# A change to a kernel

A Trainium2 kernel in raw Bass. Each change is traced through the code before it is run; then its result is given, and at the end why.

## The inputs

The reference program's inputs, by name, type and shape:

~~~text
x: float32 [2, 64, 64, 128]
L0_conv_w_qkv: float32 [128, 384]
L0_conv_b_qkv: float32 [384]
L0_conv_rpb: float32 [4, 13, 13]
L0_conv_w_proj: float32 [128, 128]
L0_conv_b_proj: float32 [128]
L1_attn_W: float32 [384, 128]
L1_attn_b: float32 [384]
L1_ffn_W: float32 [128, 128]
L1_ffn_V: float32 [128, 128]
L1_ffn_gamma: float32 [128]
L1_ffn_beta: float32 [128]
~~~

## The kernel

This version passes the check below. Parts that the changes do not touch are left out, as marked.

~~~python
import concourse.bass as bass
from concourse import mybir
from contextlib import ExitStack
def neighborhood_attention_linear_attention_rnn_kernel(
    nc: bass.Bass,
    x: bass.AP,
    w_qkv: bass.AP,
    b_qkv: bass.AP,
    rpb: bass.AP,
    w_proj: bass.AP,
    b_proj: bass.AP,
    attn_w: bass.AP,
# ... lines 13 to 22 left out
):
# ... lines 24 to 29 left out
    B, H, W, C = 2, 64, 64, 128
    NH, K = 4, 7
    HD = C // NH
    SCALE = HD ** -0.5
    PAD = K // 2
    HP, WP = H + 2 * PAD, W + 2 * PAD
    T = H * W
    NT = B * T // 128
    QR, QC = 4, 8
    Q = QR * QC
    KR, KC = QR + K - 1, QC + K - 1
    KEYS = KR * KC
    MAIN = 124
    REST = 20
    FIRST = KEYS - REST
    NEW = MAIN - FIRST
    NB = W // QC
    GBL = 128 // Q
    SB = H // QR
    ST = QR * W // 128
    HC = HD + 1
    VC = NH * HC
    GN_EPS, LN_EPS, BN_EPS, DEN_EPS = 1e-5, 1e-5, 1e-5, 1e-6
    G = 512
# ... lines 54 to 56 left out
    TG = G // 128
# ... lines 58 to 69 left out
    def wait(e, s, value):
        if not isinstance(value, int) or value > 0:
            e.wait_ge(s, value)
    with ExitStack() as whole:
# ... lines 74 to 77 left out
        def sem(name):
            return whole.enter_context(nc.semaphore(name))
        v_windows = nc.dram_tensor("v_windows", (B, NB + 2, HP, KC * VC), f32, kind="Internal").ap()
        t_map = nc.dram_tensor("t_map", (B * T, C), f32, kind="Internal").ap()
        rpb_pad = nc.dram_tensor("rpb_pad", (NH, 2 * K - 1, KC + QC - 1), f32, kind="Internal").ap()
        sb = tensors(whole)
        res = sb("res", [128, NT, C])
        ident = sb("ident", [128, 128])
# ... lines 86 to 113 left out
        def layernorm_vector(dve, norm, part):
# ... lines 115 to 122 left out
            nc.vector.tensor_tensor(diff, diff, diff, ALU.mult).then_inc(step, 1)
            nc.vector.tensor_scalar(var, var, 1.0 / C, LN_EPS, ALU.mult, ALU.add).then_inc(step, 1)
            nc.vector.tensor_scalar(mean, mean, 0.5, None, ALU.mult).then_inc(step, 1)
            dve.wait_ge(step, before + 6)
            nc.vector.scalar_tensor_tensor(out=var, in0=diff, scalar=0.25, in1=var,
                                           op0=ALU.mult, op1=ALU.add).then_inc(step, 1)
            dve.wait_ge(ln_root[norm], part + 1)
            nc.vector.reciprocal(rstd, std).then_inc(step, 1)
            dve.wait_ge(step, before + 8)
            nc.vector.scalar_tensor_tensor(out=ln_diff[:, t], in0=mean, scalar=-1.0, in1=rstd,
                                           op0=ALU.mult, op1=ALU.mult).then_inc(step, 1)
        def layernorm_scalar(act, norm, part):
            t = (EARLY, LATE)[part]
            act.wait_ge(ln_step[norm], part * LN_STEPS + 7)
            nc.scalar.activation(ln_std[:, t], ln_var[:, t], ACT.Sqrt).then_inc(ln_root[norm], 1)
        with ExitStack() as layer0:
            sb = tensors(layer0)
            q_map = sb("q_map", [128, NB, B * H, QC])
            k_map = sb("k_map", [128, B, HP, WP])
# ... lines 142 to 148 stand in the diff
            v_stored = [[sem(f"v_stored{b}{i}") for i in range(4)] for b in range(B)]
            v_border_set = sem("v_border_set")
            v_cleared = sem("v_cleared")
            bp_in = sem("bp_in")
            wp_in = sem("wp_in")
            def store_values(sp, g):
                b, s, r = g // GB, g % VT, PAD + g % GB * GR
                for src, j, c, n in ((v_tok[0::2, s, :, :], 1, PAD, TG),
                                     (v_tok[1::2, s, :, :], 1, PAD + TG, TG),
                                     (v_tok[1::2, s, TG - PAD:TG, :], 2, 0, PAD),
                                     (v_tok[0::2, s, 0:PAD, :], 0, KC - PAD, PAD)):
                    to = v_windows[b, j, r, :]
                    sp.dma_start(bass.AP(to.tensor, to.offset + c * VC,
                                         [[KC * VC, GR], [HP * KC * VC, NB], [1, n * VC]]),
                                 src.rearrange("p t c -> p (t c)")).then_inc(v_stored[b][s], 16)
            with ExitStack() as stage:
# ... lines 165 to 183 left out
                toeplitz = sb("toeplitz", [128, NH, KEYS])
# ... lines 185 to 214 left out
                GN_STEPS = 10
                FOLDS = 4
                with nc.Block() as block:
                    @block.sync
                    def _(sp):
                        sp.dma_start(ident[:], identity).then_inc(ident_in, 16)
                        for g in range(NG):
                            sp.dma_start(res[:, g * TG:(g + 1) * TG, :], x_tok[:, g * TG:(g + 1) * TG, :])\
                                .then_inc(x_in[g], 16)
                        sp.wait_ge(zero_set, 1)
                        n = PAD * VC
                        for b in range(B):
                            for r in (0, HP - PAD):
                                edge = v_windows[b, 1, r, :]
                                sp.dma_start(bass.AP(edge.tensor, edge.offset,
                                                     [[HP * KC * VC, NB], [n, KC], [1, n]]),
                                             zeros[0:NB * KC, :]).then_inc(v_border_set, 16)
                            for j, c in ((1, 0), (NB, KC - PAD)):
                                sp.dma_start(v_windows[b, j, PAD:PAD + H, c * VC:(c + PAD) * VC], zeros[0:H, :])\
                                    .then_inc(v_border_set, 16)
                        sp.dma_start(bias_tab[:, :, :, 0, :], window_mask).then_inc(mask_in, 16)
                        sp.dma_start(weights1[:, 0:3, :], attn_w.rearrange("(m p) c -> p m c", p=128))\
                            .then_inc(weights1_in, 16)
                        sp.dma_start(weights1[:, 3, :], ffn_w).then_inc(weights1_in, 16)
                        sp.dma_start(weights1[:, 4, :], ffn_v).then_inc(weights1_in, 16)
                        sp.dma_start(attn_bqk[:, 0:1], column(attn_b[0:C])).then_inc(weights1_in, 16)
                        sp.dma_start(attn_bqk[:, 1:2], column(attn_b[C:2 * C])).then_inc(weights1_in, 16)
                        sp.dma_start(attn_bv[:], row(attn_b[2 * C:3 * C]).partition_broadcast(128))\
                            .then_inc(weights1_in, 16)
                        sp.dma_start(tri[:], causal).then_inc(weights1_in, 16)
                        sp.dma_start(gamma_c[:], column(gamma)).then_inc(weights1_in, 16)
                        sp.dma_start(beta_c[:], column(beta)).then_inc(weights1_in, 16)
                        sp.dma_start(wp[:], w_proj).then_inc(wp_in, 16)
                        for g in range(NG - 1):
                            sp.wait_ge(v_out, g + 1)
                            store_values(sp, g)
                    @block.gpsimd
                    def _(pool):
# ... lines 253 to 260 left out
                        pool.dma_start(rpb_pad.rearrange("h a b -> (h a) b"),
                                       zeros[0:NH * (2 * K - 1), 0:KC + QC - 1]).then_inc(rpb_zeroed, 16)
                        nc.gpsimd.memset(v_tok[:], 1.0).then_inc(ones_set, 1)
                        for b in range(B):
                            for edge in (slice(0, PAD), slice(HP - PAD, HP)):
                                nc.gpsimd.memset(k_map[:, b, edge, :], 0.0).then_inc(k_border_set, 1)
                            for edge in (slice(0, PAD), slice(WP - PAD, WP)):
                                nc.gpsimd.memset(k_map[:, b, PAD:PAD + H, edge], 0.0).then_inc(k_border_set, 1)
                        nc.gpsimd.memset(v_rest[:], 0.0).then_inc(v_cleared, 1)
                        pool.wait_ge(rpb_zeroed, 16)
                        pool.dma_start(rpb_pad[:, :, QC - PAD - 1:QC - PAD - 1 + 2 * K - 1], rpb)\
                            .then_inc(rpb_placed, 16)
                        pool.wait_ge(rpb_placed, 16)
                        for i in range(QR):
                            for j in range(QC):
                                at = i * QC + j
                                pool.dma_start(
                                    toeplitz[at:at + 1, :, :].rearrange("p h (a b) -> p h a b", a=KR),
                                    rpb_pad[:, PAD - i:PAD - i + KR, QC - 1 - j:QC - 1 - j + KC].unsqueeze(0))\
                                    .then_inc(toeplitz_in, 16)
                        pool.wait_ge(toeplitz_in, 16 * Q)
                        for g in range(1, GBL):
                            pool.dma_start(toeplitz[g * Q:(g + 1) * Q], toeplitz[0:Q]).then_inc(toeplitz_spread, 16)
                        pool.wait_ge(mask_in, 16)
                        pool.wait_ge(toeplitz_spread, 16 * (GBL - 1))
                        for r in range(3):
                            for c in range(2):
                                nc.gpsimd.tensor_tensor(bias_tab[:, r, c, 1:NH],
                                                        bias_tab[:, r, c, 0:1].broadcast_to([128, NH - 1, KEYS]),
                                                        toeplitz[:, 1:NH], ALU.add).then_inc(bias_built, 1)
# ... lines 291 to 296 left out
                    def _(pe):
                        def turn(g):
                            pe.wait_ge(x_in[g], 16)
                            if g >= 2:
                                pe.wait_ge(xt_ready, g - 1)
                            to = ps_t[g % 2][:].rearrange("p (i n) -> p n i", i=TG)
                            for i in range(TG):
                                last = nc.tensor.transpose(to[:, i * 128 // TG:(i + 1) * 128 // TG, :],
                                                           res[:, g * TG + i, :], ident[:])
                            last.then_inc(transposed, 1)
# ... lines 307 to 323 left out
                        def project(g):
                            b, s = g // GB, g % 2
                            if g % GB == 0:
                                pe.wait_ge(folded, b * FOLDS + 1)
                            pe.wait_ge(xt_ready, g + 1)
                            cols = x_t[:, g * G:(g + 1) * G]
                            if g > 0:
                                pe.wait_ge(q_out, g)
                            nc.tensor.matmul(in_order(ps_q), wn[:, b, 0:C], cols, start=True, stop=True).then_inc(qk_mm, 1)
                            if g > 0:
                                pe.wait_ge(k_out, g)
                            nc.tensor.matmul(in_order(ps_k), wn[:, b, C:2 * C], cols, start=True, stop=True).then_inc(qk_mm, 1)
                            if g >= 2:
                                pe.wait_ge(v_out, g - 1)
                            for i in range(TG):
                                last = nc.tensor.matmul(ps_v[s][:, i, :], cols[:, i * 128:(i + 1) * 128],
                                                        wn[:, b, 2 * C:3 * C], start=True, stop=True)
                            last.then_inc(v_mm, 1)
                        def turn_weights():
                            pe.wait_ge(weights1_in, 16 * 9)
                            pe.wait_ge(xt_ready, NG)
                            for m in range(5):
                                last = nc.tensor.transpose(ps_t[m // 4][:, m % 4 * 128:(m % 4 + 1) * 128],
                                                           weights1[:, m, :], ident[:])
                            last.then_inc(weights1_turned, 1)
                        pe.wait_ge(ident_in, 16)
                        for g in range(NG):
                            turn(g)
# ... lines 352 to 354 left out
                        for g in range(NG):
                            project(g)
# ... lines 357 to 363 left out
                    def _(act):
# ... lines 365 to 371 left out
                        def queries(g):
# ... lines 373 to 376 left out
                            nc.scalar.activation(q_map[:, :, g * GR:(g + 1) * GR, :].rearrange("p j h c -> p h j c"),
                                                 ps_q[:].rearrange("p (h j c) -> p h j c", j=NB, c=QC), ACT.Identity,
                                                 bias=bqk_n[:, b, 0:1], scale=SCALE).then_inc(q_out, 1)
                        def keys(g):
                            b, r = g // GB, PAD + g % GB * GR
                            act.wait_ge(qk_mm, g * 2 + 2)
                            nc.scalar.activation(k_map[:, b, r:r + GR, PAD:PAD + W],
                                                 ps_k[:].rearrange("p (h w) -> p h w", w=W), ACT.Identity,
                                                 bias=bqk_n[:, b, 1:2]).then_inc(k_out, 1)
                        def copy_weights():
                            act.wait_ge(weights1_turned, 1)
                            nc.scalar.activation(weights1_t[:, 0:4, :].rearrange("p m c -> p (m c)"), ps_t[0][:],
                                                 ACT.Copy)
                            nc.scalar.activation(weights1_t[:, 4, :], ps_t[1][:, 0:128], ACT.Copy)\
# ... lines 391 to 396 left out
                        for g in range(NG):
                            if g == 4:
                                root(1)
                                nc.scalar.preload_act_table(ACT.Exp)
# ... lines 401 to 405 left out
                    def _(dve):
# ... lines 407 to 409 left out
                        def moments_of(b):
                            dve.wait_ge(gn_stats, (b + 1) * GB)
                            at, one = b * GN_STEPS, slice(b, b + 1)
                            nc.vector.bn_aggr(moments[:, b, :], gstats[:, b * GB:(b + 1) * GB, :]
                                              .rearrange("p g s -> p (g s)")).then_inc(gn_step, 1)
                            dve.wait_ge(gn_step, at + 1)
                            nc.vector.tensor_tensor(gsq[:, one], moments[:, b, 0:1], moments[:, b, 0:1], ALU.mult)\
                                .then_inc(gn_step, 1)
                            dve.wait_ge(gn_step, at + 2)
                            nc.vector.tensor_tensor(moments[:, b, 1:2], moments[:, b, 1:2], gsq[:, one], ALU.add)\
                                .then_inc(gn_step, 1)
                        def scales(b):
                            at, one = b * GN_STEPS, slice(b, b + 1)
                            dve.wait_ge(gn_group, b + 1)
                            nc.vector.tensor_copy(group[:, b, :], ps_g[:, 0:2]).then_inc(gn_step, 1)
                            dve.wait_ge(gn_step, at + 4)
                            nc.vector.tensor_tensor(gstd[:, one], group[:, b, 0:1], group[:, b, 0:1], ALU.mult)\
# ... lines 427 to 429 left out
                            dve.wait_ge(gn_step, at + 6)
# ... lines 431 to 434 left out
                            dve.wait_ge(gn_step, at + 8)
                            nc.vector.scalar_tensor_tensor(out=gshift[:, one], in0=group[:, b, 0:1], scalar=-1.0,
                                                           in1=gscale[:, one], op0=ALU.mult, op1=ALU.mult)\
                                .then_inc(gn_step, 1)
                            dve.wait_ge(weights_in, 16 * 5)
                            nc.vector.tensor_scalar(wn[:, b, :], wqkv[:], gscale[:, one], None, ALU.mult)\
                                .then_inc(folded, 1)
                            dve.wait_ge(gn_step, at + 9)
                            nc.vector.tensor_copy(gshift_cols[:, b, :], gshift[:, one].broadcast_to([128, 128]))\
                                .then_inc(gn_step, 1)
                        def biases(b):
# ... lines 446 to 449 left out
                            nc.vector.tensor_scalar(bqk_n[:, b, 0:1], bqk_n[:, b, 0:1], SCALE, None, ALU.mult)\
                                .then_inc(folded, 1)
                        def values(g):
# ... lines 453 to 456 left out
                            nc.vector.tensor_tensor(
                                v_tok[:, s].rearrange("p t (h c) -> p t h c", c=HC)[:, :, :, 0:HD],
                                ps_v[g % 2][:].rearrange("p t (h c) -> p t h c", c=HD),
                                bv_n[:, b, :].rearrange("p (h c) -> p h c", c=HD).unsqueeze(1)
                                .broadcast_to([128, TG, NH, HD]), ALU.add).then_inc(v_out, 1)
# ... lines 462 to 473 left out
                        for g in range(NG):
                            values(g)
                            if g == 2:
                                scales(1)
                            if g == 5:
                                biases(1)
                                dve.wait_ge(folded, 2 * FOLDS)
            with ExitStack() as stage:
                sb = tensors(stage)
                pb = banks(stage)
                STRIPS = B * SB
                SC = 2 * NH
                probs = sb("probs", [128, 2, 2, NH, KEYS])
                probs_rest = sb("probs_rest", [128, 2, 2, NH * REST])
                negmax = sb("negmax", [128, 2, 2, NH])
# ... lines 489 to 494 stand in the diff
                ps_s = [pb(f"ps_s{i}", [128, 512]) for i in range(NH)]
                ps_key = [pb(f"ps_key{i}", [128, NH, 128]) for i in range(2)]
# ... lines 497 to 508 stand in the diff
                inverted = sem("inverted")
                normalised = sem("normalised")
                o_turned = sem("o_turned")
                o_out = sem("o_out")
                v_in = [sem(f"v_in{i}") for i in range(VS)]
                projected = sem("projected")
                added = sem("added")
                bias_added = sem("bias_added")
                measured = sem("measured")
                def out_w(g):
                    return ps_o[:, g * VC:(g + 1) * VC]
                def out_p(i):
                    return ps_s[i][:, OC:OC + C]
# ... lines 522 to 537 stand in the diff
                            b, r, s = n // SB, n % SB, n % VS
                            if n >= VS:
                                sp.wait_ge(weighed, n - VS + 1)
                            win = v_windows[b, 1, r * QR, :]
                            sp.dma_start(v_main[:, s], bass.AP(win.tensor, win.offset,
                                                               [[VC, 128], [HP * KC * VC, NB], [1, VC]]))\
                                .then_inc(v_in[s], 16)
                            for h in range(NH):
                                sp.dma_start(v_rest[h * REST + NEW:(h + 1) * REST, s, :, h * HC:(h + 1) * HC],
# ... lines 547 to 552 stand in the diff
                            if n % SB == 0:
                                for s in range(VT):
                                    sp.wait_ge(v_stored[n // SB][s], 64 * (GB // VT))
                            load_values(n)
                            if n == 0:
# ... lines 558 to 567 stand in the diff
                                    for h in range(NH):
# ... lines 569 to 644 stand in the diff
                            r = n % SB
                            rows = 0 if r == 0 else 2 if r == SB - 1 else 1
                            for g in range(2):
                                for h in range(NH):
                                    nc.vector.tensor_tensor_reduce(
# ... lines 650 to 656 stand in the diff
                        def normalise(m):
                            dve.wait_ge(weighed, m + 1)
                            for g in range(2):
                                nc.vector.reciprocal(
                                    inverse[:, g, :],
# ... lines 662 to 672 stand in the diff
                            for i in range(ST):
                                last = nc.vector.tensor_tensor(res[:, m * ST + i, :], out_p(i), res[:, m * ST + i, :],
                                                               ALU.add)
                            last.then_inc(added, 1)
                        def measure(m):
# ... lines 678 to 683 stand in the diff
                            if n >= 5:
                                residual(n - 5)
                            if n < STRIPS:
                                bias(n)
                            if 1 <= n <= STRIPS:
                                main_out(n - 1)
                            if 2 <= n <= STRIPS + 1:
                                normalise(n - 2)
                            if n >= 5:
                                measure(n - 5)
                            if n == STRIPS + 2:
                                dve.wait_ge(measured, EARLY.stop)
                                layernorm_vector(dve, 0, 0)
                    @block.scalar
# ... lines 698 to 711 stand in the diff
                                .then_inc(rest_out, 1)
                        def strip_out(m):
                            act.wait_ge(o_turned, m + 1)
                            nc.scalar.activation(
# ... lines 716 to 721 stand in the diff
                                exponential(n, 1, range(NH // 2))
                            if 1 <= n <= STRIPS:
                                main_out(n - 1)
                            if n < STRIPS:
                                exponential(n, 1, range(NH // 2, NH))
                            if 1 <= n <= STRIPS:
                                rest(n - 1)
                            if n >= 3:
                                strip_out(n - 3)
                        nc.scalar.preload_act_table(ACT.Sqrt)
                        layernorm_scalar(act, 0, 0)
        with ExitStack() as stage:
            sb = tensors(stage)
            pb = banks(stage)
            z = sb("z", [128, 2, TG, C])
            z_t = sb("z_t", [128, 2, G])
# ... lines 738 to 782 left out
            def steps(e, ahead, step, between=None):
# ... lines 784 to 786 left out
                for b in range(B):
                    if b and between:
                        between()
                    with e.Fori(b * GB // 2 + (b == 0), (b + 1) * GB // 2 - (b == B - 1)) as r:
# ... lines 791 to 798 left out
            with nc.Block() as block:
                @block.gpsimd
                def _(pool):
                    nc.gpsimd.memset(v_one[:], 1.0).then_inc(one_set, 1)
                    pool.wait_ge(one_set, 1)
                    pool.sem_inc(q_ready, 2)
                    def combine(g, s):
                        pool.wait_ge(qk_read, g * 2 + 3)
                        pool.sem_inc(clip_begun, 1)
# ... lines 808 to 810 left out
                        wait(pool, n_made, g)
# ... lines 812 to 818 left out
                def _(pe):
                    pe.sem_inc(n_made, 1)
                    def turn_z(g, s):
                        pe.wait_ge(z_ready, g + 1)
                        for i in range(TG):
                            last = nc.tensor.transpose(ps_z[:, i, :], z[:, s, i, :], ident[:])
                        last.then_inc(z_turned, 1)
# ... lines 826 to 831 left out
                    def make_v(s):
                        for i in range(TG):
                            last = nc.tensor.matmul(ps_v[:, i, :], z_t[:, s, i * 128:(i + 1) * 128], attn_wt[:, 2, :],
                                                    start=True, stop=True)
                        last.then_inc(v_made, 1)
# ... lines 837 to 840 left out
                    def step(g, s):
# ... lines 842 to 847 left out
                        for i in range(TG):
                            t = slice(i * 128, (i + 1) * 128)
                            last = nc.tensor.matmul(ps_w[:, i, :], qk_t[:, s, 1, t], qk_t[:, s, 0, t],
                                                    start=True, stop=True)
                        last.then_inc(w_made, 1)
# ... lines 853 to 856 left out
                        for i in range(TG):
                            last = nc.tensor.transpose(ps_z[:, i, :], qk_t[:, s, 1, i * 128:(i + 1) * 128], ident[:])
                        last.then_inc(k_turned, 1)
# ... lines 860 to 867 left out
                        for i in range(TG):
                            if i == TG - 1 and not is_first(g):
                                pe.wait_ge(res_ready, g * TG - (TG - 2))
                            last = nc.tensor.matmul(kv_bank(i), k_tok[:, s, i, :], v_one[:, s, i, :],
                                                    start=True, stop=True)
                        last.then_inc(kv_made, 1)
                    def outputs(g, s):
# ... lines 875 to 877 left out
                        for i in range(TG):
                            nc.tensor.matmul(n_bank(i), weights[:, s, i, :], v_one[:, s, i, :], start=True, stop=False)
                            last = nc.tensor.matmul(n_bank(i), qk_t[:, s, 0, i * 128:(i + 1) * 128], kv[:, s, i, :],
                                                    start=False, stop=True)
                        last.then_inc(n_made, 1)
# ... lines 883 to 885 left out
                def _(act):
                    act.sem_inc(qk_read, 2)
                    act.sem_inc(k_out2, 1)
                    def normalise(g, s):
                        for i in range(TG):
                            t = g * TG + i
                            last = nc.scalar.activation(z[:, s, i, :], tile(res, t), ACT.Identity,
                                                        bias=z_shift[:, ds(t, 1)], scale=ln_rstd[:, ds(t, 1)])
                        last.then_inc(z_ready, 1)
# ... lines 895 to 898 left out
                    def exponentials(g, s):
                        for m, bank, free in ((0, ps_q, q_ready), (1, ps_k, k_ready)):
                            act.wait_ge(qk_made, g * 2 + (m + 1))
                            act.wait_ge(free, g + 1)
# ... lines 903 to 912 left out
                    def step(g, s):
# ... lines 914 to 916 left out
                        nc.scalar.activation(k_tok[:, s], ps_z[:], ACT.Copy).then_inc(k_out2, 1)
# ... lines 918 to 925 left out
                def _(sp):
                    for g in range(NG):
                        sp.wait_ge(res_ready, g * TG + (TG + 1))
# ... lines 929 to 931 left out
                def _(dve):
                    for i in range(TG):
                        last = nc.vector.tensor_scalar(z[:, 0, i, :], res[:, i, :], ln_mean[:, i:i + 1],
                                                       ln_rstd[:, i:i + 1], ALU.subtract, ALU.mult)
                    last.then_inc(z_ready, 1)
                    layernorm_vector(dve, 0, 1)
                    dve.wait_ge(one_set, 1)
                    dve.sem_inc(w_masked, 1)
                    dve.sem_inc(res_ready, 1)
                    dve.sem_inc(k_ready, 2)
# ... lines 942 to 953 left out
                    def outputs(g):
# ... lines 955 to 963 left out
                        for i in reversed(range(TG)):
                            t = g * TG + i
                            nc.vector.scalar_tensor_tensor(out=tile(res, t), in0=n_bank(i)[:, 0:C],
                                                           scalar=den[:, i:i + 1], in1=tile(res, t),
                                                           op0=ALU.mult, op1=ALU.add).then_inc(res_ready, 1)
# ... lines 969 to 1009 left out
        with ExitStack() as stage:
# ... lines 1011 to 1037 left out
            ps_x = [pb(f"ps4_x{i}", [128, G]) for i in range(2)]
# ... lines 1039 to 1073 left out
            def normalise(e, i, tiles, ready):
# ... lines 1075 to 1077 left out
                for k in tiles:
                    t = i * TG + k
                    last = e.tensor_scalar(z[:, i % 2, k, :], res[:, t, :], ln_mean[:, t:t + 1],
                                           ln_rstd[:, t:t + 1], ALU.subtract, ALU.mult)
                last.then_inc(ready, 1)
            with nc.Block() as block:
                @block.sync
                def _(sp):
                    for b in range(B):
                        sp.wait_ge(t_stored[b], GB * 16)
                        sp.dma_start(chunked[:, b], t_chunks[:, b]).then_inc(chunked_in[b], 16)
                    first = 0
                    for s in ENDS:
                        sp.wait_ge(y_added, 2 + s + 1)
# ... lines 1092 to 1101 left out
                def _(pe):
                    def turn(g, s, pair=0):
                        pe.wait_ge(z_ready_v, g + 1)
                        pe.wait_ge(z_ready_p, g + 1)
                        if s == 0:
                            pe.wait_ge(z_ready_a, pair + 1)
                        pe.wait_ge(z_out, g + 1)
                        for i in range(TG):
                            last = nc.tensor.transpose(ps_a[s][:, i, :], z[:, s, i, :], ident[:])
                        last.then_inc(z_turned, 1)
# ... lines 1112 to 1126 left out
                    nc.tensor.transpose(ps_w, w_scaled[:], ident[:]).then_inc(wn_turned, 1)
# ... lines 1128 to 1131 left out
                    def turn_state(b, s):
                        nc.tensor.transpose(ps_a[s][:, b, :], latest[:, b, s, :], ident[:]).then_inc(y_turned, 1)
# ... lines 1134 to 1158 left out
                    nc.tensor.transpose(ps_1[0:1, 0:128], worst[:], ident[:]).then_inc(gap_turned, 1)
                @block.scalar
                def _(act):
                    act.sem_inc(z_out, 2)
                    def normalise_one(i):
                        t = i * TG + A_TILE
                        nc.scalar.activation(z[:, i % 2, A_TILE, :], res[:, t, :], ACT.Identity,
                                             bias=ln_diff[:, t:t + 1], scale=ln_rstd[:, t:t + 1])\
# ... lines 1167 to 1182 left out
                    nc.scalar.activation(wn_t[:], ps_w, ACT.Copy).then_inc(wn_ready, 1)
                    act.wait_ge(bn_step, 6)
                    act.wait_ge(constants_set, 2)
                    for b in range(B):
                        act.sem_inc(warmed[b], 1)
# ... lines 1188 to 1193 left out
                    for s in range(L):
                        for b in range(B):
                            act.wait_ge(step_made[b], s + 1)
                            nc.scalar.activation(latest[:, b, s % 2, :], ps_r[b][s % 2][:], ACT.Sigmoid,
                                                 bias=bshift[:]).then_inc(step_done[b], 1)
                @block.vector
                def _(dve):
                    dve.sem_inc(wx_read, 2)
                    def statistics(g, s):
                        dve.wait_ge(wx_made, g + 1)
                        nc.vector.bn_stats(tile(bstats, g), ps_x[s][:]).then_inc(wx_read, 1)
# ... lines 1205 to 1221 left out
                    nc.vector.scalar_tensor_tensor(out=bshift[:], in0=bmv[:, 0:1], scalar=bscale[:],
                                                   in1=gamma_c[:], op0=ALU.mult, op1=ALU.mult).then_inc(bn_step, 1)
                    dve.wait_ge(bn_step, 5)
                    nc.vector.tensor_tensor(bshift[:], beta_c[:], bshift[:], ALU.subtract).then_inc(bn_step, 1)
                    dve.sem_inc(y_added, 2)
# ... lines 1227 to 1243 left out
            with nc.Block() as block:
                @block.sync
                def _(sp):
                    sp.wait_ge(y_stored, 16 * len(ENDS))
# ... lines 1248 to 1268 left out
                def _(act):
                    flag = act.alloc_register("act_apart")
                    act.reg_load(flag, apart[0:1, 0:1])
                    with act.If_ne(flag, 0):
                        act.wait_ge(single_start, 1)
                        act.sem_inc(single_done, 1)
# ... lines 1275 to 1284 left out
                        for b in range(B):
                            with act.Fori(0, L) as i:
                                nc.scalar.activation(one_step[:], half(states, i, b), ACT.Copy).then_inc(single_done, 1)
                                act.wait_ge(single_made, i + (T + 1 + b * L))
                                act.wait_ge(y_stored, i * 16 + 16 * (len(ENDS) + b * L))
                                nc.scalar.activation(one_out[:], ps_1[:, 0:128], ACT.Copy).then_inc(single_out, 1)
# ... lines 1291 to 1299 left out
def _window_mask():
# ... lines 1301 to 1303 left out
    def inside(first, n, keys):
        at = first + np.arange(n)
# ... lines 1306 to 1312 left out
    for g in range(groups):
        for a, r in enumerate(rows):
            for half in range(side):
                at = half * groups + g
# ... lines 1317 to 1340 left out
~~~

## The check

Each version is built for the chip and then run in the instruction-level simulator with its race detector on. The run must end, and the outputs must be finite and agree with the reference within bounds. A version can fail by a data race, a semaphore race, a deadlock, NaN or inf, wrong values, a read of memory that it has not written, or a refusal by the build. The simulator fills memory that was never written with NaN and refuses most reads of bytes that still belong to an earlier tile.

## Change 1, to the kernel above

~~~diff
--- before.py
+++ after.py
@@ -142,7 +142,7 @@
             bias_tab = sb("bias_tab", [128, 3, 2, NH, KEYS])
             wp = sb("wp", [128, C])
             bp = sb("bp", [128, C])
-            VS = 3
+            VS = 2
             v_rest = sb("v_rest", [NH * REST, VS, NB, VC])
             VT = 4
             v_tok = sb("v_tok", [128, VT, TG, VC])
@@ -489,6 +489,8 @@
                 main_t = sb("main_t", [128, 2, 2, NH, 128])
                 rest_t = sb("rest_t", [NH * REST, 2, 2, 128])
                 v_main = sb("v_main", [128, VS, NB, VC])
+                q_now = sb("q_now", [128, 2, NB, Q])
+                k_now = sb("k_now", [128, 2, KR, WP])
                 inverse = sb("inverse", [128, 2, NH])
                 o_n = sb("o_n", [128, 2, 2, C])
                 o_t = sb("o_t", [128, 2, QR * W])
@@ -497,12 +499,14 @@
                 ps_x = pb("ps_x", [128, 4, 128])
                 ps_o = pb("ps_o", [128, 512])
                 OC = 2 * KEYS
+                q_placed = sem("q_placed")
+                k_placed = sem("k_placed")
                 scored = sem("scored")
-                biased = sem("biased")
-                exponentiated = sem("exponentiated")
+                biased = [sem(f"biased{i}") for i in range(2)]
+                exponentiated = [sem(f"exponentiated{g}") for g in range(2)]
+                BIASED = 8 * (1 + NH)
                 gathered = sem("gathered")
                 turned = sem("turned")
-                main_out_a = sem("main_out_a")
                 main_out_v = sem("main_out_v")
                 rest_out = sem("rest_out")
                 weighed = sem("weighed")
@@ -522,16 +526,35 @@
                 with nc.Block() as block:
                     @block.gpsimd
                     def _(pool):
+                        def place_queries(n):
+                            nc.gpsimd.tensor_copy(q_now[:, n % 2].rearrange("p j (r c) -> p j r c", r=QR),
+                                                  q_map[:, :, n * QR:(n + 1) * QR, :]).then_inc(q_placed, 1)
+                        def place_keys(n):
+                            b, r = n // SB, n % SB * QR
+                            nc.gpsimd.tensor_copy(k_now[:, n % 2], k_map[:, b, r:r + KR, :]).then_inc(k_placed, 1)
+                        def gather(n, g):
+                            pool.wait_ge(exponentiated[g], n + 4)
+                            last = nc.gpsimd.tensor_copy(probs_rest[:, n % 2, g, :].rearrange("p (h k) -> p h k", h=NH),
+                                                         probs[:, n % 2, g, :, FIRST:KEYS])
+                            if g == 1:
+                                last.then_inc(gathered, 1)
+                        pool.sem_inc(gathered, 3)
+                        for n in range(2):
+                            place_keys(n)
+                            place_queries(n)
                         pool.wait_ge(bp_in, 16)
                         for n in range(STRIPS):
+                            if n + 2 < STRIPS:
+                                pool.wait_ge(scored, n + 1)
+                                place_keys(n + 2)
+                            gather(n, 0)
+                            if n + 2 < STRIPS:
+                                place_queries(n + 2)
+                            gather(n, 1)
                             t = slice(n * ST, (n + 1) * ST)
                             nc.gpsimd.tensor_tensor(res[:, t, :], res[:, t, :],
                                                     bp[:].unsqueeze(1).broadcast_to([128, ST, C]), ALU.add)\
                                 .then_inc(bias_added, 1)
-                            for g in range(2):
-                                pool.wait_ge(exponentiated, n * SC + (g + 1) * NH)
-                                nc.gpsimd.tensor_copy(probs_rest[:, n % 2, g, :].rearrange("p (h k) -> p h k", h=NH),
-                                                      probs[:, n % 2, g, :, FIRST:KEYS]).then_inc(gathered, 1)
                     @block.sync
                     def _(sp):
                         def load_values(n):
@@ -547,6 +570,7 @@
                                              bass.AP(win.tensor, win.offset + MAIN * VC + h * HC,
                                                      [[VC, REST - NEW], [HP * KC * VC, NB], [1, HC]]))\
                                     .then_inc(v_in[s], 16)
+                        sp.sem_inc(v_in[1], BIASED)
                         sp.wait_ge(v_border_set, 16 * 4 * B)
                         sp.wait_ge(v_cleared, 1)
                         for n in range(STRIPS):
@@ -558,10 +582,38 @@
                                 store_values(sp, NG - 1)
                     @block.tensor
                     def _(pe):
-                        def score(n):
-                            if n > 0:
-                                pe.wait_ge(biased, n * SC)
-                            b, r = n // SB, n % SB
+                        def turn_output(n, s):
+                            pe.wait_ge(o_out, n + 2)
+                            pe.wait_ge(normalised, n + 2)
+                            for g in range(2):
+                                last = nc.tensor.transpose(ps_x[:, 2 + g, :], o_n[:, 1 - s, g, :], ident[:])
+                            last.then_inc(o_turned, 1)
+                        def turn(n, s):
+                            for g in range(2):
+                                pe.wait_ge(exponentiated[g], n + 3)
+                                for h in range(NH):
+                                    last = nc.tensor.transpose(ps_key[g][0:MAIN, h, :], probs[:, 1 - s, g, h, 0:MAIN],
+                                                               ident[:])
+                                last.then_inc(turned, 1)
+                            pe.wait_ge(gathered, n + 3)
+                            for g in range(2):
+                                last = nc.tensor.transpose(ps_x[0:NH * REST, g, :], probs_rest[:, 1 - s, g, :], ident[:])
+                            last.then_inc(turned, 1)
+                        def project(n, s, scores=True):
+                            pe.wait_ge(o_out, n + 2)
+                            if scores:
+                                pe.wait_ge(biased[0], BIASED * (n + 1))
+                            else:
+                                pe.wait_ge(added, n - 4)
+                            for i in range(ST):
+                                last = nc.tensor.matmul(out_p(i), o_t[:, s, i * 128:(i + 1) * 128],
+                                                        wp[:], start=True, stop=True)
+                            last.then_inc(projected, 1)
+                        def score(n, s):
+                            pe.wait_ge(wp_in, 16)
+                            pe.wait_ge(biased[1], BIASED * (n + 1))
+                            pe.wait_ge(k_placed, n + 2)
+                            pe.wait_ge(q_placed, n + 2)
                             for g in range(2):
                                 for j in range(GBL):
                                     at = g * GBL + j
@@ -569,76 +621,55 @@
                                         hd = slice(h * HD, (h + 1) * HD)
                                         last = nc.tensor.matmul(
                                             ps_s[h][j * Q:(j + 1) * Q, g * KEYS:(g + 1) * KEYS],
-                                            q_map[hd, at, n * QR:(n + 1) * QR, :].rearrange("p r c -> p (r c)"),
-                                            k_map[hd, b, r * QR:r * QR + KR, at * QC:at * QC + KC],
+                                            q_now[hd, 1 - s, at, :], k_now[hd, 1 - s, :, at * QC:at * QC + KC],
                                             start=True, stop=True, tile_position=(h * HD, j * Q))
                             last.then_inc(scored, 1)
-                        def weigh(m):
-                            s = m % VS
-                            pe.wait_ge(v_in[s], (m // VS + 1) * 16 * (1 + NH))
-                            pe.wait_ge(main_out_a, m + 1)
-                            pe.wait_ge(main_out_v, m + 1)
-                            pe.wait_ge(rest_out, m + 1)
-                            if m > 0:
-                                pe.wait_ge(normalised, 2 * m)
+                        def weigh(n, s):
+                            pe.wait_ge(v_cleared, 1)
+                            pe.wait_ge(v_in[1 - s], BIASED * (n + 1))
+                            pe.wait_ge(rest_out, n + 2)
+                            pe.wait_ge(main_out_v, n + 2)
+                            pe.wait_ge(normalised, n + 3)
                             for g in range(2):
                                 for j in range(GBL):
                                     q = slice(j * Q, (j + 1) * Q)
-                                    nc.tensor.matmul(out_w(g)[q, :], rest_t[:, m % 2, g, q], v_rest[:, s, g * GBL + j, :],
+                                    nc.tensor.matmul(out_w(g)[q, :], rest_t[:, 1 - s, g, q],
+                                                     v_rest[:, 1 - s, g * GBL + j, :],
                                                      start=True, stop=False, tile_position=(0, j * Q))
                                 for h in range(NH):
                                     for j in range(GBL):
                                         q, hc = slice(j * Q, (j + 1) * Q), slice(h * HC, (h + 1) * HC)
-                                        last = nc.tensor.matmul(out_w(g)[q, hc], main_t[0:MAIN, m % 2, g, h, q],
-                                                                v_main[0:MAIN, s, g * GBL + j, hc],
+                                        last = nc.tensor.matmul(out_w(g)[q, hc], main_t[0:MAIN, 1 - s, g, h, q],
+                                                                v_main[0:MAIN, 1 - s, g * GBL + j, hc],
                                                                 start=False, stop=(h == NH - 1),
                                                                 tile_position=(0, j * Q))
                             last.then_inc(weighed, 1)
-                        def turn_output(m):
-                            pe.wait_ge(normalised, 2 * m + 2)
-                            for g in range(2):
-                                last = nc.tensor.transpose(ps_x[:, 2 + g, :], o_n[:, m % 2, g, :], ident[:])
-                            last.then_inc(o_turned, 1)
-                        def turn(m):
-                            for g, free in ((0, main_out_a), (1, main_out_v)):
-                                pe.wait_ge(exponentiated, m * SC + (g + 1) * NH)
-                                if m > 0:
-                                    pe.wait_ge(free, m)
-                                for h in range(NH):
-                                    last = nc.tensor.transpose(ps_key[g][0:MAIN, h, :], probs[:, m % 2, g, h, 0:MAIN],
-                                                               ident[:])
-                                last.then_inc(turned, 1)
-                            pe.wait_ge(gathered, 2 * m + 2)
-                            for g in range(2):
-                                last = nc.tensor.transpose(ps_x[0:NH * REST, g, :], probs_rest[:, m % 2, g, :], ident[:])
-                            last.then_inc(turned, 1)
-                        def project(m):
-                            pe.wait_ge(o_out, m + 1)
-                            n = m + 4
-                            if n < STRIPS:
-                                pe.wait_ge(biased, n * SC + NH + ST)
-                            elif m > 0:
-                                pe.wait_ge(added, m)
-                            for i in range(ST):
-                                last = nc.tensor.matmul(out_p(i), o_t[:, m % 2, i * 128:(i + 1) * 128],
-                                                        wp[:], start=True, stop=True)
-                            last.then_inc(projected, 1)
-                        pe.wait_ge(wp_in, 16)
-                        for n in range(STRIPS + 4):
-                            if n < STRIPS:
-                                score(n)
-                            if 2 <= n <= STRIPS + 1:
-                                weigh(n - 2)
-                            if 2 <= n <= STRIPS + 1:
-                                pe.wait_ge(rest_out, n - 1)
-                            if 4 <= n <= STRIPS + 3:
-                                pe.wait_ge(o_out, n - 3)
-                            if 3 <= n <= STRIPS + 2:
-                                turn_output(n - 3)
-                            if 1 <= n <= STRIPS:
-                                turn(n - 1)
-                            if n >= 4:
-                                project(n - 4)
+                        for n in range(-1, 4):
+                            if n >= 3:
+                                turn_output(n, n % 2)
+                            if n >= 1:
+                                turn(n, n % 2)
+                            score(n, n % 2)
+                            if n >= 1:
+                                weigh(n, n % 2)
+                        with pe.Fori(2, STRIPS // 2 - 1) as r:
+                            for s in range(2):
+                                n = r * 2 + s
+                                turn_output(n, s)
+                                turn(n, s)
+                                project(n, s)
+                                score(n, s)
+                                weigh(n, s)
+                        for n in range(STRIPS - 2, STRIPS + 4):
+                            if n < STRIPS + 3:
+                                turn_output(n, n % 2)
+                            if n < STRIPS + 1:
+                                turn(n, n % 2)
+                            project(n, n % 2, n < STRIPS)
+                            if n < STRIPS - 1:
+                                score(n, n % 2)
+                            if n < STRIPS + 1:
+                                weigh(n, n % 2)
                     @block.vector
                     def _(dve):
                         def bias(n):
@@ -650,7 +681,7 @@
                                         out=probs[:, n % 2, g, h, :], in0=ps_s[h][:, g * KEYS:(g + 1) * KEYS],
                                         in1=bias_tab[:, rows, g, h, :], scale=-1.0, scalar=3.0e38,
                                         op0=ALU.add, op1=ALU.min,
-                                        accum_out=negmax[:, n % 2, g, h:h + 1]).then_inc(biased, 1)
+                                        accum_out=negmax[:, n % 2, g, h:h + 1]).then_inc(biased[h // 2], BIASED // 4)
                         def main_out(m):
                             dve.wait_ge(turned, 3 * m + 2)
                             nc.vector.tensor_copy(main_t[0:MAIN, m % 2, 1], ps_key[1][0:MAIN]).then_inc(main_out_v, 1)
@@ -662,11 +693,11 @@
                                     out_w(g).rearrange("p (h c) -> p h c", c=HC)[:, :, HD]).then_inc(inverted, 1)
                             for g in range(2):
                                 dve.wait_ge(inverted, 2 * m + g + 1)
-                                nc.vector.tensor_tensor(
+                                last = nc.vector.tensor_tensor(
                                     o_n[:, m % 2, g, :].rearrange("p (h c) -> p h c", c=HD),
                                     out_w(g).rearrange("p (h c) -> p h c", c=HC)[:, :, 0:HD],
-                                    inverse[:, g, :].unsqueeze(2).broadcast_to([128, NH, HD]), ALU.mult)\
-                                    .then_inc(normalised, 1)
+                                    inverse[:, g, :].unsqueeze(2).broadcast_to([128, NH, HD]), ALU.mult)
+                            last.then_inc(normalised, 1)
                         def residual(m):
                             dve.wait_ge(bias_added, m + 1)
                             dve.wait_ge(projected, m + 1)
@@ -678,6 +709,9 @@
                             dve.wait_ge(added, m + 1)
                             for t in range(m * ST, (m + 1) * ST):
                                 nc.vector.bn_stats(ln_stats[:, t, :], res[:, t, :]).then_inc(measured, 1)
+                        dve.sem_inc(biased[1], BIASED)
+                        dve.sem_inc(main_out_v, 2)
+                        dve.sem_inc(normalised, 4)
                         for n in range(STRIPS + 5):
                             if n < STRIPS:
                                 dve.wait_ge(scored, n + 1)
@@ -698,14 +732,14 @@
                     def _(act):
                         def exponential(n, g, heads):
                             for h in heads:
-                                act.wait_ge(biased, n * SC + g * NH + h + 1)
-                                nc.scalar.activation(probs[:, n % 2, g, h, :], probs[:, n % 2, g, h, :], ACT.Exp,
-                                                     bias=negmax[:, n % 2, g, h:h + 1], scale=-1.0)\
-                                    .then_inc(exponentiated, 1)
+                                act.wait_ge(biased[h // 2], (n + h // 2) * BIASED + (g * 2 + h % 2 + 1) * (BIASED // 4))
+                                last = nc.scalar.activation(probs[:, n % 2, g, h, :], probs[:, n % 2, g, h, :], ACT.Exp,
+                                                            bias=negmax[:, n % 2, g, h:h + 1], scale=-1.0)
+                                if h == NH - 1:
+                                    last.then_inc(exponentiated[g], 1)
                         def main_out(m):
                             act.wait_ge(turned, 3 * m + 1)
-                            nc.scalar.activation(main_t[0:MAIN, m % 2, 0], ps_key[0][0:MAIN], ACT.Copy)\
-                                .then_inc(main_out_a, 1)
+                            nc.scalar.activation(main_t[0:MAIN, m % 2, 0], ps_key[0][0:MAIN], ACT.Copy)
                         def rest(m):
                             act.wait_ge(turned, 3 * m + 3)
                             nc.scalar.activation(rest_t[:, m % 2], ps_x[0:NH * REST, 0:2, :], ACT.Copy)\
@@ -716,6 +750,10 @@
                                 o_t[:, m % 2, :].rearrange("p (r j c) -> p j r c", r=QR, j=NB),
                                 ps_x[:, 2:4, :].rearrange("p g (j r c) -> p (g j) r c", j=GBL, r=QR), ACT.Copy)\
                                 .then_inc(o_out, 1)
+                        act.sem_inc(o_out, 5)
+                        act.sem_inc(exponentiated[0], 3)
+                        act.sem_inc(exponentiated[1], 3)
+                        act.sem_inc(rest_out, 2)
                         for n in range(STRIPS + 3):
                             if n < STRIPS:
                                 exponential(n, 0, range(NH))
~~~

### Trace

1. The diff, hunk by hunk:
 - `VS = 3` becomes 2: v_rest and v_main have two slots.
 - New SBUF `q_now` and `k_now`.
 - New semaphores q_placed and k_placed. biased and exponentiated are split in two, BIASED = 8·(1+4) = 40, and main_out_a is gone.
 - Pool: place_queries, place_keys, gather with a seed of 3, and the bias add moved after the gathers.
 - Sync: seeds `v_in[1]` with 40.
 - PE: all helpers re-indexed, with a `Fori(2, 15)` in the middle. Banks touched are ps_s[0..3], ps_key, ps_x and ps_o.
 - Vector: increments of 10 on `biased[h // 2]`, one normalised increment per strip, and seeds biased[1] 40, main_out_v 2, normalised 4.
 - Scalar: new waits, one exponentiated increment per group, seeds o_out 5, exponentiated 3 each, rest_out 2.

2. Space. One slot of v_rest and one of v_main give back 2·8·132·4 = 8448 bytes per partition. q_now takes 2·8·32·4 = 2048 and k_now 2·10·70·4 = 5600, together 7648. The total shrinks once both stages' tensors are live.

3. Which strip each PE helper handles. `score(n, s)` reads slot 1-s. At n=-1, s=1 gives slot 0, so it is strip 0. The prologue covers n=-1..3 (strips 0..4), the Fori covers n=4..29 (strips 5..30), and the tail has n=30 (strip 31). That makes 32 scores, and score(n) is strip n+1. turn(n) and weigh(n) run for n=1..32, strip n-1. turn_output runs for n=3..34, strip n-3. project runs for n=4..35, strip n-4.

4. v_in. Each load adds 5·16 = 80 to `v_in[n % 2]`. weigh(1) is strip 0: v_in[0] ≥ 80, one load. weigh(2) is strip 1: v_in[1] ≥ 120 = 40+80. weigh(32) is strip 31: v_in[1] ≥ 1320 = 40+16·80. All match in full. Slot reuse waits for weighed ≥ n-1, so strip n-2 has finished with the slot.

5. Exponential waits. The vector loop runs g outer, h inner. In strip n, biased[0] goes 10, 20, 30, 40 for (g0,h0), (g0,h1), (g1,h0), (g1,h1). The wait `(g * 2 + h % 2 + 1) * 10` matches. For h=2,3 the extra `h // 2` times 40 equals the seed. For n=0, h=2, g=0 the wait is 50 = 40+10, which is correct. So biased[1] counts 40·(strips biased + 1).

6. Removed main_out_a. Does anything order the scalar copy of ps_key[0] before weigh reads main_t and before the next turn? The scalar engine is a strict FIFO, by the Trainium skill's TensorE page on queue depths, and rest(m) follows main_out(m). weigh waits `rest_out, n + 2`, which with seed 2 means n strips, including n-1. The next turn follows that weigh on PE, so ps_key is free.

7. Other seeded waits. turn(1): exponentiated ≥ 4 = 3+1, gathered ≥ 4 = 3+1. turn_output(3): normalised ≥ 5 = 4+1 and o_out ≥ 5, met by the seed, with nothing earlier in ps_x[2:4]. weigh(1): normalised ≥ 4, the seed. weigh(2): ≥ 5, strip 0 normalised before ps_o is overwritten. project(4): o_out ≥ 6 = 5+1. In the tail, project(35): o_out ≥ 37 = 5+32 and added ≥ 31. No count is unreachable.

8. Pool placement. place_keys(2) writes slot 0 after scored ≥ 1. place_queries(2) follows gather(0, 0), whose wait on exponentiated[0] ≥ 4 comes after the same score. score(1) is strip 2 and needs k_placed ≥ 3 and q_placed ≥ 3, which these supply. Pool reads and writes only SBUF here. k_map and q_map were written in the previous Block.

9. score against bias. The old code had `pe.wait_ge(biased, n * SC)` before scoring strip n: all eight reads of strips 0..n-1 had to be done before ps_s was overwritten. The new line is `pe.wait_ge(biased[1], BIASED * (n + 1))`. Score(n) writes strip n+1, so strips 0..n must have been biased. By step 5 that is biased[1] = 40·(n+2), because of `dve.sem_inc(biased[1], BIASED)`. The wait asks for 40·(n+1), one strip too few.

10. By hand. n=-1: the wait is for 0, strip 0 goes into ps_s[0..3], scored = 1. n=0: the wait is for 40, which the seed alone meets. k_placed ≥ 2 and q_placed ≥ 2 are met by the Pool's first two unconditional placements. wp_in is already loaded. turn and weigh do not run at n=0. PE therefore starts strip 1 into `ps_s[h][j * Q:..., g * KEYS:...]`, the same columns 0..279, while the vector engine is released by scored ≥ 1 to read those columns for strip 0.

11. Does anything transitive close it? Pool's initial placements do not wait on the vector engine. The vector seed precedes bias(0), so 40 says nothing about bias(0). At n=1 the wait is 80, strip 0 only, while strip 1 must have been read. q_placed ≥ 3 implies exponentials of strip 0 group 0 only. turn(1) also speaks only of strip 0.

12. A middle trip, n=4. project waits `biased[0], 200` = 5 strips, so heads 0 and 1 of strip 4 have been read. Then score(4) waits biased[1] ≥ 200 = seed + 4 strips, strips 0..3. ps_s[2] and ps_s[3] may still be under read for strip 4. biased[0] reaches 200 at (g1,h1), before (g1,h2) and (g1,h3) are read. The gap therefore persists for those banks through n=30.

13. Consequence. A TensorE write and a VectorE read of one bank and quadrant have no order between them. The Trainium skill's PSUM page calls this a collision whichever columns are touched. Strip 0's scores could also be replaced by strip 1's, giving wrong values, but the unordered access comes first under a race detector.

14. Weighing. Space, the v_in counts, the removed main_out_a and the other seeds hold. The off-by-one in score's wait on the seeded biased[1] is open from the second score onwards on every schedule. A data race on ps_s between score(0) on PE and bias(0) on the vector engine is the forecast. A hang is not expected, since the wait is too weak rather than too strong.

Verdict before the run: it fails with a data race (chance of passing: 3 in 100).

### Result

The version failed with a data race.

~~~text
PsumBankConflict: PSUM bank conflict (core 0): PE WRITE(ps_s0) and the earlier DVE READ(ps_s0) both use PSUM bank 0, partitions 0-31, and nothing orders them: the earlier instruction is DVE instruction #61 and engine PE is only synchronized with DVE instructions through #60.
Prior Instruction I-2079 : DVE TENSOR_TENSOR_REDUCE_ADD_MIN out=[dt.float32@probs_set:[[2240, 128], [1, 140]], dt.float32@negmax_set:[[16, 128], [1, 1]]] in=[dt.float32@ps_s0_set:[[512, 128], [1, 140]], dt.float32@bias_tab_set:[[3360, 128], [1, 140]], 300000000000000000000000000000000000000, -1] isa_opcode=174 verify=True op_name=TENSOR_TENSOR_REDUCE_ADD_MIN rd1_en=True subdim=0 shape=CustomDveShape.TTSS imm2=0.0 row=1 perf_max=0 stateful=False 
Current Instruction I-1276 :  PE Matmult wait:S[q_placed]>=2 out=[dt.float32@ps_s0_set:[[512, 32], [1, 140]]] in=[dt.float32@k_now_set+700:[[1400, 32], [70, 10], [1, 14]], dt.float32@q_now_set+256:[[512, 32], [1, 32]]] start_tensor_calc=True stop_tensor_calc=True tile_size=(32, 32) tile_position=(0, 0) 
~~~

## Trying a fix

Steps 9 to 11 found this fault. DVE instruction #61 is `bias(0)` at g 0, h 0; the PE Matmult, reading `k_now_set+700` and `q_now_set+256`, is `score(0)` placing strip 1. The seed alone meets its wait for 40. The repair must count strip n: 40·(n+2).

~~~diff
--- before.py
+++ after.py
@@ -612,5 +612,5 @@
                         def score(n, s):
                             pe.wait_ge(wp_in, 16)
-                            pe.wait_ge(biased[1], BIASED * (n + 1))
+                            pe.wait_ge(biased[1], BIASED * (n + 2))
                             pe.wait_ge(k_placed, n + 2)
                             pe.wait_ge(q_placed, n + 2)
~~~

`score(0)` now waits for 80, the seed plus all of strip 0; since (g 1, h 3) is read last, all four banks are free. `score(-1)` asks for 40, which the seed gives. The last call, n=30, asks for 1280 of 1320, so no count is out of reach. The order on PE is the old one rotated, so no cycle is expected. The remaining risk is a fault in placements or tail that the first race hid. Chance of passing: 90 in 100.

The patched version passed the check.

The pass confirms that with `score` waiting for 40·(n+2), no race or deadlock remains in the simulator; the patched version was not run on a chip. The patch cures the fault. It restores the order that the kernel had before the change and adds no more. The split semaphores, seeds, placements, two slots and `Fori` all stay.

## Why change 1 failed

The deciding rule comes from the message and the Trainium skill's PSUM page: two engines on one bank and quadrant must be ordered. Before the change `pe.wait_ge(biased, n * SC)`, on a semaphore without a seed, gave that order. By that page a chip is harmed too: an overlap raises `PSUM_COLLISION` with wrong data. Strip 1 may also overwrite unread scores.

The trace in hindsight. The forecast was right. Step 9 decided it by finding the wait one strip short, and step 10 traced n=0 to the very pair in the message. The recount agrees: seed 40, 40 per strip, 1320 for the last `v_in[1]` wait, 37 for the last `o_out` wait, 32 scores, 8448 bytes freed against 7648 added. Step 12's later exposure, `ps_s[2]` and `ps_s[3]` at n=4, has the same cause; the failing run stopped earlier, so it was not reached. The patched version lacks it, since its wait at n=4 is for 240, the seed plus five strips. That version also keeps every seed, the two slots and the missing `main_out_a`, which supports the closures in steps 2 and 4 to 8 as far as the simulator goes.

To carry over. When a semaphore gets a starting increment so that a loop's first wait can be uniform, recompute every wait on it as seed plus real events, and check at the first trip with something to protect that the seed alone does not satisfy the wait that guards the overwrite, in PSUM or in SBUF.
